# A change to a kernel

A Trainium2 kernel in raw Bass. Each change is traced through the code before it is run; then its result is given, and at the end why.

## The inputs

From the reference program:

~~~python
kernel_name = 'mk_lm_tower_d2_tok_ids256_r4_1a3ced'
~~~

The reference program's inputs, by name, type and shape:

~~~text
x: int32 [8, 512]
L0_tok_emb_byte: float32 [64, 64]
L0_tok_hash_tables: float32 [4, 1024, 64]
L0_tok_Wq: float32 [64, 64]
L0_tok_bq: float32 [64]
L0_tok_conv_w: float32 [64, 1, 4]
L0_tok_conv_b: float32 [64]
L0_tok_Win: float32 [132, 128]
L0_tok_b_in: float32 [128]
L0_tok_Wg: float32 [128, 32]
L0_tok_bg: float32 [32]
L0_tok_Wi: float32 [128, 32]
L0_tok_bi: float32 [32]
L0_tok_Wo: float32 [32, 128]
L0_tok_bo: float32 [128]
L0_tok_ln_g: float32 [128]
L0_tok_ln_b: float32 [128]
L0_tok_mlp_w: float32 [3, 128, 128]
L0_tok_mlp_b: float32 [3, 128]
L0_tok_Wout: float32 [128, 64]
L0_tok_bout: float32 [64]
L0_attn_Wq: float32 [64, 64]
L0_attn_bq: float32 [64]
L0_attn_Wk: float32 [64, 64]
L0_attn_bk: float32 [64]
L0_attn_Wv: float32 [64, 64]
L0_attn_bv: float32 [64]
L0_attn_Wo: float32 [64, 64]
L0_attn_bo: float32 [64]
L0_attn_shift_logits: float32 [4, 4]
L0_attn_alibi_slope: float32 [4]
L0_ffn_W1: float32 [64, 256]
L0_ffn_b1: float32 [256]
L0_ffn_Wg: float32 [256, 8]
L0_ffn_bg: float32 [8]
L0_ffn_Wd: float32 [8, 256, 64]
L0_ffn_bd: float32 [8, 64]
L1_attn_Wqkv: float32 [64, 1536]
L1_attn_bqkv: float32 [1536]
L1_attn_W0: float32 [512, 64]
L1_attn_b0: float32 [64]
L1_ffn_Wq_pk: float32 [64, 512]
L1_ffn_pk_keys: float32 [2, 64, 8, 32]
L1_ffn_Wq: float32 [64, 512]
L1_ffn_keys_table: float32 [32768, 64]
L1_ffn_values_table: float32 [32768, 64]
L1_ffn_Wo: float32 [512, 64]
~~~

## The kernel

This version passes the check below. Parts that the changes do not touch are left out, as marked.

~~~python
from contextlib import ExitStack
import concourse.bass as bass
from concourse import mybir
F32 = mybir.dt.float32
BF16 = mybir.dt.bfloat16
I32 = mybir.dt.int32
U32 = mybir.dt.uint32
ALU = mybir.AluOpType
ACT = mybir.ActivationFunctionType
AX = mybir.AxisListType
P = 128
D = 64
B, T = 8, 512
NTOK = B * T
TT = T // P
# ... lines 16 to 18 left out
        self.eng, self.sem, self.n = eng, sem, 0
    def did(self, ins):
        ins.then_inc(self.sem, 1)
        self.n += 1
        return self.n
    def wait(self, n=None):
        self.eng.wait_ge(self.sem, self.n if n is None else n)
# ... lines 26 to 29 left out
def held(eng, sem, value, passed):
    eng.wait_ge(sem, value)
    eng.sem_inc(passed, 1)
def bc(ap, axis, n):
    a = ap.unsqueeze(axis)
    shape = list(a.shape)
    shape[axis] = n
    return a.broadcast_to(shape)
# ... lines 38 to 48 left out
        ins = dve.tensor_scalar(xn[:, t, :], x[:, t, :], moments[:, t, 0:1], std[:, t:t + 1], ALU.subtract, ALU.mult)
# ... lines 50 to 58 left out
E_TOK, H_TOK, S_TOK, KC, NM, NR = 64, 128, 32, 4, 4, 3
VOCAB, BASE, HASH_MOD = 64, 257, 1024
WINDOWS, MATCH_OFFSETS = (2, 4, 8, 16), (1, 2, 4, 8)
NW, WMAX, CHUNK = len(WINDOWS), 16, 32
# ... lines 63 to 83 left out
        def sb(name, shape, dt=F32):
            return ctx.enter_context(nc.sbuf_tensor("tok_" + name, shape, dt))
# ... lines 86 to 88 left out
        def sem(name):
            sems.append(ctx.enter_context(nc.semaphore("tok_" + name)))
            return sems[-1]
# ... lines 92 to 116 left out
        ident = sb("ident", [P, P])
# ... lines 118 to 207 left out
        R = range(2)
        chars = sb("chars", [VOCAB, 2, T], I32)
        shifted = sb("shifted", [NM, 2, T], I32)
        own = sb("own", [NM, 2, T], I32)
        idx_now = sb("idx_now", [P, 2, TT * NW], I32)
        rows = [sb(f"rows{b}", [P, TT, NW, E_TOK]) for b in R]
# ... lines 214 to 248 left out
        S = {n: sem(n) for n in names.split()}
        dve_steps, pool_passed, pe_passed = sem("dve_steps"), sem("pool_passed"), sem("pe_passed")
# ... lines 251 to 462 left out
FB = 2 * T - P
# ... lines 464 to 467 left out
STACK = len(QPARTS) * DH0
def shifted_attention(nc, w, h_in, h_out):
    with ExitStack() as ctx:
        def sb(name, shape, dt=F32):
            return ctx.enter_context(nc.sbuf_tensor("at0_" + name, shape, dt))
# ... lines 473 to 475 left out
        def sem(name):
            sems.append(ctx.enter_context(nc.semaphore("at0_" + name)))
            return sems[-1]
# ... lines 479 to 484 left out
        wo = sb("wo", [D + 1, D])
# ... lines 486 to 491 left out
        ident = sb("ident", [P, P])
# ... lines 493 to 496 left out
        bias = sb("bias", [P, HEADS0, NSH, FB])
# ... lines 498 to 508 left out
        rest = [sb(f"rest{k}", [STACK, T]) for k in range(2)]
# ... lines 510 to 513 left out
        prob = [sb(f"prob{k}", [P, NSH, T]) for k in range(2)]
        psum_p = [sb(f"psum_p{k}", [P, NSH // 2, T]) for k in range(3)]
        probT = [sb(f"probT{k}", [P, TT, P]) for k in range(2)]
        rowmax = [sb(f"rowmax{k}", [P, NSH // 2]) for k in range(2)]
        negmax = [sb(f"negmax{k}", [P, 1]) for k in range(2)]
# ... lines 519 to 526 left out
        ps_c = ps("ps_c", [P, T])
        ps_v = ps("ps_v", [P, T])
# ... lines 529 to 532 left out
        S = {n: sem(n) for n in names.split()}
        dve_steps, gp_steps = sem("dve_steps"), sem("gp_steps")
        dve_passed, pe_passed, sp_passed = sem("dve_passed"), sem("pe_passed"), sem("sp_passed")
# ... lines 536 to 629 left out
        with nc.Block() as block:
# ... lines 631 to 646 left out
            def _(dve):
# ... lines 648 to 668 left out
                def stacks(k, b, m):
                    dst = kS[b][m // 2][:, PAD0:] if m % 2 else qS[b][m // 2][:, :]
# ... lines 671 to 726 left out
                    dve.sem_inc(S["y_ready"], 1)
# ... lines 728 to 809 left out
            def _(pe):
# ... lines 811 to 833 left out
                def body(i, b, more):
# ... lines 835 to 852 left out
                    def values(u):
                        h = u % HEADS0
                        pe.wait_ge(S["pT_ready"], UNITS * i + u + 1)
                        if u >= 2:
                            pe.wait_ge(S["context_part"], UNITS * i + u - 1)
                        for t in range(TT):
                            mm = pe.matmul([ps_c, ps_v][u % 2][:, u * DH0:(u + 1) * DH0], probT[u % 2][:, t, :], vsum[b][:, t, h * DH0:(h + 1) * DH0],
                                           start=(t == 0), stop=(t == TT - 1))
                        mm.then_inc(S["ctx_ps"], 1)
# ... lines 862 to 885 left out
HEADS1 = 8
PAIRS = HEADS1 // 2
ROWS3 = 3 * NTOK
BD_PARTS = 3
def experts_and_projection(nc, w, w1_, h_in, h_out, qkvT):
    with ExitStack() as ctx:
        def sb(name, shape, dt=F32):
            return ctx.enter_context(nc.sbuf_tensor("exp_" + name, shape, dt))
# ... lines 894 to 896 left out
        def sem(name):
            sems.append(ctx.enter_context(nc.semaphore("exp_" + name)))
            return sems[-1]
        R = range(2)
# ... lines 901 to 912 left out
        ident = sb("ident", [P, P])
# ... lines 914 to 921 left out
        prob = sb("prob", [P, TT, EXPERTS])
# ... lines 923 to 926 left out
        best = sb("best", [P, TT])
# ... lines 928 to 930 left out
        rows = [sb(f"rows{f}", [P, T, 3]) for f in range(PAIRS)]
# ... lines 932 to 934 left out
        ps_r = [ps(f"ps_r{k}") for k in range(3)]
# ... lines 936 to 939 left out
        S = {n: sem(n) for n in names.split()}
        dve_steps, dve_passed, pe_passed, sp_passed = sem("dve_steps"), sem("dve_passed"), sem("pe_passed"), sem("sp_passed")
# ... lines 942 to 1000 left out
        with nc.Block() as block:
# ... lines 1002 to 1005 left out
                sp.sem_inc(S["y_stored"], 32)
# ... lines 1007 to 1033 left out
            def _(dve):
# ... lines 1035 to 1045 left out
                def first():
                    dve.sem_clear(dve_steps)
                    moment(0, 0)
                    normalised(0, 0)
                    transposed(0, xnT[0])
                    s.restart()
                def copy_rows(k, f):
                    dve.wait_ge(stored[f], 16 * k + 16)
                    dve.wait_ge(S["rows_ps"], 12 * k + 3 * f + 1)
                    dve.tensor_copy(rows[f][:, :, 0], ps_r[0][:, :]).then_inc(S["rows_dve"], 1)
                def route(k):
                    dve.wait_ge(S["T_ps"], use_gates(k) + 1)
                    g = ps_T[:, 0:TT * EXPERTS].rearrange("p (t e) -> p t e", e=EXPERTS)
                    s.did(dve.tensor_reduce(pmax[:, :], g, AX.X, ALU.max))
                    s.wait()
                    dve.tensor_tensor(prob[:, :, :], g, bc(pmax[:, :], 2, EXPERTS), ALU.subtract).then_inc(S["T_used"], 1)
                    dve.wait_ge(S["gates_exp"], k + 1)
                    s.did(dve.tensor_reduce(psum_e[:, :], prob[:, :, :], AX.X, ALU.add))
# ... lines 1064 to 1108 left out
                        dve.sem_inc(S["y_ready"], 1)
# ... lines 1110 to 1200 left out
HEADS2, NKEYS, DKEY, TOPK = 8, 64, 32, 16
NKV = NKEYS * NKEYS
GROUPS = 2 * HEADS2
LOW = -3.0e38
# ... lines 1205 to 1213 left out
CANDS = sum((e - a) * n for a, e, n in RUNS)
KV = 2 * D
GSLOTS = 5
UN = TT * HEADS2
class Round:
    def __init__(self, c):
        self.c = c
        self.par = c % 2
        self.dia = c < B - 1
        self.mix = 0 <= c < B
        self.cau = c >= 1
    def at(self, each, offset):
        return each * self.c + offset
    def chosen(self, t):
        return 0 <= 4 * self.c + t + 2 < B * TT
    def compared(self, t):
        return 0 <= 4 * self.c + t + 3 < B * TT
    def front_uses(self, t):
        if self.c < 0:
            return t + 3 * max(0, t - 1)
        each = 3 if not self.dia else 4
        return self.at(16, 13 + each * t)
def rounds(eng, body):
    for c in range(-1, B + 1):
        body(Round(c))
# ... lines 1239 to 1252 stand in the diff
            return ctx.enter_context(nc.sbuf_tensor("sq_" + name, shape, dt))
        def ps(name):
            return ctx.enter_context(nc.psum_tensor("sq_" + name, [P, 512], F32))
        sems = []
        def sem(name):
# ... lines 1258 to 1272 stand in the diff
        stats = sb("stats", [P, 6])
        moments = sb("moments", [P, 2])
# ... lines 1275 to 1280 left out
        wq = sb("wq", [D, HEADS2 * D])
        head_base_i = sb("head_base_i", [P, HEADS2], I32)
        head_base = sb("head_base", [P, HEADS2])
        cand_id_i = sb("cand_id_i", [P, CANDS], I32)
# ... lines 1285 to 1296 stand in the diff
        is_cand = [sb(f"is_cand{k}", [P, TOPK, CANDS]) for k in R]
        row_f = sb("row_f", [P, HEADS2, TOPK])
        row = [sb(f"row{b}", [P, HEADS2, TOPK], I32) for b in range(3)]
        weight = [sb(f"weight{b}", [P, HEADS2, TOPK]) for b in range(3)]
        wsum = sb("wsum", [P, HEADS2])
        rows = [sb(f"rows{k}", [P, TOPK, KV]) for k in range(GSLOTS)]
        qT = [sb(f"qT{b}", [P, PAIRS, T]) for b in R]
        kv = [sb(f"kv{b}", [P, TT, 2, HEADS2, D]) for b in R]
        future = sb("future", [P, P])
        wo = sb("wo", [P, PAIRS, D])
        c_x = sb("c_x", [P, TT, D])
        kT = sb("kT", [P, PAIRS, T])
        c_negmax, c_sums, c_inv = (sb("c_" + n, [P, UN]) for n in ("negmax", "sums", "inv"))
        prob = [sb(f"prob{k}", [P, T]) for k in R]
        probT = [sb(f"probT{k}", [P, T]) for k in R]
        out = [sb(f"out{k}", [P, HEADS2, D]) for k in R]
        outT = sb("outT", [P, PAIRS, P])
        y = sb("y", [P, TT, D])
        ps_d = [ps(f"ps_d{k}") for k in R]
        ps_v = ps("ps_v")
        ps_f = ps("ps_f")
        ps_c = [ps(f"ps_c{k}") for k in R]
# ... lines 1319 to 1329 stand in the diff
            @block.sync
            def _(sp):
                for dst, src in ((wpkT, "Wq_pkT"), (keysT, "keysT")):
                    sp.dma_start(dst[:, :, :], w2[src]).then_inc(loaded, 16)
# ... lines 1334 to 1354 left out
            def _(pe):
                pe.wait_ge(loaded, 32)
                for g in range(GROUPS):
                    if g == 8:
                        pe.wait_ge(dve_made, 1)
                    mm = pe.matmul(ps_f[0:D, (g % 8) * NKEYS:(g % 8 + 1) * NKEYS], wpkT[:, g, :], keysT[:, g, :], start=True, stop=True)
                    if g % 8 == 7:
                        mm.then_inc(pe_made, 1)
            @block.vector
# ... lines 1364 to 1369 stand in the diff
                for half in R:
                    dve.wait_ge(pe_made, half + 1)
                    dve.tensor_copy(wsim[:, half * 512:(half + 1) * 512], ps_f[0:D, :]).then_inc(dve_made, 1)
# ... lines 1373 to 1390 stand in the diff
                            sp.wait_ge(mid_stored[t], r.at(16, 16))
# ... lines 1392 to 1402 stand in the diff
                sp.wait_ge(S["y_stored"], 16 * (B + 1))
            @block.gpsimd
            def _(pool):
                def body(r):
# ... lines 1407 to 1413 stand in the diff
                            pool.indirect_dma_start(rows[r.at(UN, j) % GSLOTS][:, k, :], None, w2["table"],
                                                    bass.IndirectOffsetOnAxis(row[(4 * r.c + t) % 3][:, h, k:k + 1], 0)).then_inc(gathered[r.at(UN, j) % GSLOTS], 16)
                rounds(pool, body)
            @block.tensor
            def _(pe):
                pe.sem_inc(S["d_exp"], 2)
                pe.sem_inc(S["d_vals_used"], 1)
                pe.sem_inc(S["f_used"], 1)
                pe.sem_inc(S["c_scores"], 1)
                pe.sem_inc(S["c_probs"], 2)
                pe.sem_inc(S["t_used"], 1)
                pe.sem_inc(S["o_used"], 1)
                pe.sem_inc(S["mix_used"], 1)
# ... lines 1427 to 1439 stand in the diff
                        f = slice((h % 2) * D, (h % 2 + 1) * D)
# ... lines 1441 to 1474 stand in the diff
                            pe.wait_ge(S["d_vals_used"], r.at(TT, TT + (u + 1) // HEADS2 + 1))
                        pe.wait_ge(S["rows_weighted"], r.at(UN, u + 1))
                        slot = rows[r.at(UN, u) % GSLOTS]
                        for g in range(TOPK // 4):
                            mm = pe.matmul(ps_v[:, :], ident[:, :], slot[:, 4 * g:4 * g + 4, :].rearrange("p k c -> p (k c)"), start=(g == 0), stop=(g == TOPK // 4 - 1))
                        mm.then_inc(S["mix_ps"], 1)
                    if r.cau:
                        pe.wait_ge(S["q_ready"], r.at(TT, 0))
                        held(pe, S["kv_ready"], r.at(1, 0), pe_passed)
                        for f in range(PAIRS):
                            pe.wait_ge(S["t_used"], t_at(f + 1))
                            for t in range(TT):
                                mm = pe.transpose(ps_t[:, t * P:(t + 1) * P], kv[1 - r.par][:, t, 0, 2 * f:2 * f + 2, :].rearrange("p h c -> p (h c)"), ident[:, :])
                            mm.then_inc(S["t_ps"], 1)
# ... lines 1489 to 1497 stand in the diff
                        if r.cau:
                            if j + 1 < UN:
# ... lines 1500 to 1506 stand in the diff
                            pe.wait_ge(S["f_used"], r.front_uses(t) + h - 1)
                            if h < 4:
                                mm = pe.matmul(ps_f[:, :], x, wsim[:, (h - 2) * 512:(h - 1) * 512], start=True, stop=True)
                            else:
# ... lines 1511 to 1516 stand in the diff
                            pe.wait_ge(S["d_vals_used"], r.at(TT, TT + t + 1))
# ... lines 1518 to 1533 stand in the diff
                    if r.cau:
# ... lines 1535 to 1546 stand in the diff
                                w_ = (t + 1) * P
                                act.wait_ge(S["c_max"], r.at(UN, j + 1 - UN))
                                act.activation(prob[j % 2][:, 0:w_], ps_c[j % 2][:, 0:w_], ACT.Exp, bias=c_negmax[:, j:j + 1],
                                               accum_out=c_sums[:, j:j + 1]).then_inc(S["c_probs"], 1)
                            if 1 <= j <= UN:
# ... lines 1552 to 1559 stand in the diff
                            n = tile % TT
                            act.wait_ge(S["f_ps"], r.front_uses(t) + h - 1)
                            if h < 4:
                                if h == 2:
                                    act.wait_ge(S["sim_used"], tile + 1)
                                ins = act.activation(sim[tile % 2][:, (h - 2) * HEADS2:(h - 1) * HEADS2, :], ps_f[:, :].rearrange("p (g k) -> p g k", k=NKEYS), ACT.Copy)
# ... lines 1566 to 1568 left out
                                    act.sem_inc(S["sim_ready"], 1)
                            else:
                                past(act, S["c_scores"], r.at(UN, 8 * t + 1 - UN))
                                half = tile // TT % 2
                                act.activation(qT[half][:, :, n * P:(n + 1) * P], ps_f[:, :].rearrange("p (f t) -> p f t", t=P), ACT.Copy,
                                               scale=float(D) ** -0.5).then_inc(S["f_used"], 1)
                                act.wait_ge(S["f_used"], r.front_uses(t) + 4)
                                act.sem_inc(S["q_ready"], 1)
                        if j < UN and h == 6 and r.chosen(t):
# ... lines 1578 to 1580 left out
                            act.activation(wt[:, :, :], wt[:, :, :], ACT.Exp).then_inc(S["weight_exp"], 1)
                        if j < UN and h == 7 and r.dia:
                            a = d_attn[:, t * HEADS1:(t + 1) * HEADS1]
                            act.wait_ge(S["d_pre"], r.at(TT, TT + t + 1))
                            act.activation(a, a, ACT.Exp).then_inc(S["d_attn"], 1)
                            act.wait_ge(S["moments_ready"], r.at(TT, TT + t + 1))
# ... lines 1587 to 1594 stand in the diff
                                act.wait_ge(S["weight_ready"], r.at(TT, t + 1))
                            n = r.at(UN, j)
                            act.wait_ge(gathered[n % GSLOTS], 16 * TOPK * (n // GSLOTS + 1))
                            slot = rows[n % GSLOTS]
# ... lines 1599 to 1627 stand in the diff
                    dve.wait_ge(S["d_vals"], r.at(TT, TT + t + 1))
                    dve.tensor_tensor(weighted[:, :, :], ps_v[:, :].rearrange("p (h o) -> p h o", o=D), bc(d_attn[:, units], 2, D), ALU.mult).then_inc(S["d_vals_used"], 1)
                    dve.wait_ge(S["d_vals_used"], r.at(TT, TT + t + 2))
# ... lines 1631 to 1641 stand in the diff
                    dve.wait_ge(S["moments_ready"], r.at(TT, TT + t + 1))
                    dve.wait_ge(S["std_ready"], r.at(TT, TT + t + 1))
                    s.did(dve.reciprocal(std[:, :], std[:, :]))
                    past(dve, S["f_ps"], r.front_uses(t))
                    s.wait()
# ... lines 1647 to 1684 stand in the diff
                def table_rows(heads):
                    for h in heads:
# ... lines 1687 to 1700 stand in the diff
                            s.wait()
                            dve.sem_inc(S["sim_used"], 1)
                    elif piece in (4, 5):
                        next8(range(8 * (piece - 4), 8 * (piece - 3)), top, top_at, sim_rest)
# ... lines 1705 to 1713 stand in the diff
                    elif piece in (10, 11, 12, 13):
                        s.wait()
# ... lines 1716 to 1722 stand in the diff
                        s.did(dve.reciprocal(wsum[:, :], wsum[:, :]))
                        s.wait()
                        dve.tensor_tensor(weight[b][:, :, :], weight[b][:, :, :], bc(wsum[:, :], 2, TOPK), ALU.mult).then_inc(S["weight_ready"], 1)
                def store_mix(r, u):
                    t, h = divmod(u, HEADS2)
                    dve.wait_ge(S["mix_ps"], r.at(UN, u + 1))
                    dve.tensor_reduce(kv[r.par][:, t, :, h, :], ps_v[:, :].rearrange("p (k m c) -> p m c k", k=4, m=2), AX.X, ALU.add).then_inc(S["mix_used"], 1)
                    if u == UN - 1:
                        dve.wait_ge(S["mix_used"], r.at(UN, UN + 1))
                        dve.sem_inc(S["kv_ready"], 1)
                def causal_max(r, u):
# ... lines 1734 to 1759 stand in the diff
                        if j < UN and r.chosen(t) and 2 * h < 15:
# ... lines 1761 to 1773 stand in the diff
                    s.restart()
                rounds(dve, body)
# ... lines 1776 to 1782 left out
def build(nc, a, out):
    outs = [nc.dram_tensor(f"h{n}", (NTOK, D), F32, kind="Internal").ap() for n in range(4)] + [out]
    tok = {k[7:]: v for k, v in a.items() if k.startswith("L0_tok_")}
    xpad = nc.dram_tensor("chars_padded", (B, WMAX + T), I32, kind="Internal").ap()
# ... lines 1787 to 1790 left out
    qkvT = nc.dram_tensor("qkvT", (PAIRS, P, ROWS3), F32, kind="Internal").ap()
# ... lines 1792 to 1823 left out
~~~

## The check

Each version is built for the chip and then run in the instruction-level simulator with its race detector on. The run must end, and the outputs must be finite and agree with the reference within bounds. A version can fail by a data race, a semaphore race, a deadlock, NaN or inf, wrong values, a read of memory that it has not written, or a refusal by the build. The simulator fills memory that was never written with NaN and refuses most reads of bytes that still belong to an earlier tile. The race detector takes semaphore waits and drains, with what follows from them, as order. Queue order serves between TensorE's matmuls and transposes, except in the row-tile case below; on another engine it does not order a compute instruction's write after an earlier compute instruction's read, whatever the distance. It also counts as data races, when nothing orders them, two engines on one PSUM bank and 32-partition quadrant, reads included; two matmuls from different row tiles of one tiling mode into one bank and quadrant; and two Pool instructions in which different Q7 cores both read or both write the same 16 partitions, the cores being counted from each operand's start partition. A wait on an engine's compute instruction covers its earlier compute instructions. Most reads of SBUF or PSUM bytes last written under another tensor's name are refused, padding included.

## Change 1, to the kernel above

~~~diff
--- before.py
+++ after.py
@@ -1239,14 +1239,18 @@
 def past(eng, sem, value):
     if not isinstance(value, int) or value > 0:
         eng.wait_ge(sem, value)
-def idx_probs(u):
-    return PAIRS + u + max(0, (u - 1) // HEADS2)
-def idx_outs(t):
-    return PAIRS + min(8 * t + 9, UN) + t
-TUSES = PAIRS + UN + TT
-OUSES = UN + TT
-def idx_values(u):
-    return u + u // HEADS2
+def transposed_uses():
+    at, n = {}, PAIRS
+    for j in range(UN + 4):
+        if 1 <= j <= UN:
+            at["prob", j - 1] = n
+            n += 1
+        if j >= 10 and j % HEADS2 == 2:
+            at["out", j // HEADS2 - 1] = n
+            at["y", j // HEADS2 - 1] = n + 1
+            n += 2
+    return at, n
+T_AT, TUSES = transposed_uses()
 def sequence_pipeline(nc, w1, w2, qkvT, h_in, h_mid, h_out):
     with ExitStack() as ctx:
         def sb(name, shape, dt=F32):
@@ -1258,15 +1262,17 @@
             sems.append(ctx.enter_context(nc.semaphore("sq_" + name)))
             return sems[-1]
         R = range(2)
-        SCALE = float(D) ** -0.5
         ident = sb("ident", [P, P])
         eps = sb("eps", [P, 1])
         w0 = sb("w0", [P, PAIRS, 2 * D])
         b0 = sb("b0", [P, D])
-        d_q, d_k, d_v = (sb("d_" + n, [P, PAIRS, T]) for n in "qkv")
-        d_x = sb("d_x", [P, TT, D])
-        d_negmax, d_bias, d_diag, d_sums, d_attn = (sb("d_" + n, [P, UN]) for n in ("negmax", "bias", "diag", "sums", "attn"))
-        diag_out = [sb(f"diag_out{k}", [P, P]) for k in R]
+        d_q = [sb(f"d_q{k}", [P, PAIRS, T]) for k in R]
+        d_k = [sb(f"d_k{k}", [P, PAIRS, P]) for k in R]
+        d_v = [sb(f"d_v{k}", [P, PAIRS, P]) for k in R]
+        d_x = [sb(f"d_x{k}", [P, TT, D]) for k in R]
+        d_negmax, d_sums, d_attn = (sb("d_" + n, [P, UN]) for n in ("negmax", "sums", "attn"))
+        d_prod = sb("d_prod", [P, PAIRS, P])
+        head_sum = sb("head_sum", [P, 2])
         exp_out = [sb(f"exp_out{k}", [P, T]) for k in R]
         weighted = sb("weighted", [P, HEADS1, D])
         mid = sb("mid", [P, TT, D])
@@ -1285,12 +1291,10 @@
         cand_id = sb("cand_id", [P, CANDS])
         sim = [sb(f"sim{b}", [P, GROUPS, NKEYS]) for b in R]
         sim_rest = sb("sim_rest", [P, GROUPS, NKEYS])
-        top = sb("top", [P, GROUPS, TOPK])
+        tops = sb("tops", [P, 2, 2, HEADS2, TOPK])
         top_at = sb("top_at", [P, GROUPS, TOPK], U32)
-        top_at_f = sb("top_at_f", [P, GROUPS, TOPK])
-        cand = sb("cand", [P, HEADS2, CANDS])
+        cands = sb("cands", [P, 2, HEADS2, CANDS])
         cand_rest = sb("cand_rest", [P, HEADS2, CANDS])
-        cand_row = sb("cand_row", [P, HEADS2, CANDS])
         best = sb("best", [P, HEADS2, TOPK])
         best_at = sb("best_at", [P, HEADS2, TOPK], U32)
         best_at_f = sb("best_at_f", [P, HEADS2, TOPK])
@@ -1319,11 +1323,12 @@
         ps_t = ps("ps_t")
         ps_o = ps("ps_o")
         loaded, gp_made, dve_made, pe_made, zeroed = sem("loaded"), sem("gp_made"), sem("dve_made"), sem("pe_made"), sem("zeroed")
-        names = ("d_in d_used d_scores d_bias d_exp d_pre d_attn d_vals d_vals_used mid_ready "
+        names = ("d_q_in d_q_scaled d_scores d_bias d_exp d_prod_ready d_dots d_pre d_attn d_vals d_vals_used mid_ready "
                  "moments_ready std_ready xn_ready f_ps f_used sim_ready sim_used best_centred weight_exp row_ready "
-                 "mix_used weight_ready rows_weighted mix_ps q_ready kv_ready c_in c_used c_scores c_max c_probs t_ps t_used o_ps o_used y_ready y_stored")
+                 "mix_used weight_ready rows_weighted mix_ps q_ready kv_ready c_in c_used c_scores c_max c_probs t_ps t_used c_vals o_used y_ready y_stored")
         S = {n: sem(n) for n in names.split()}
         mid_stored = [sem(f"mid_stored{t}") for t in range(TT)]
+        d_kv_in = [sem(f"d_kv_in{k}") for k in R]
         dve_steps, sp_passed, dve_passed, pe_passed, pool_passed = (sem(n) for n in ("dve_steps", "sp_passed", "dve_passed", "pe_passed", "pool_passed"))
         gathered = [nc.alloc_semaphore(f"sq_gathered{k}") for k in range(GSLOTS)]
         with nc.Block() as block:
@@ -1364,6 +1369,9 @@
             def _(dve):
                 dve.memset(w0[:, :, :], 0.0).then_inc(zeroed, 1)
                 dve.memset(eps[:, :], EPS)
+                for half in R:
+                    for column in R:
+                        dve.memset(head_sum[half * D:(half + 1) * D, column:column + 1], float(half == column))
                 dve.wait_ge(gp_made, 4)
                 dve.tensor_copy(head_base[:, :], head_base_i[:, :])
                 dve.tensor_copy(cand_id[:, :], cand_id_i[:, :])
@@ -1373,18 +1381,19 @@
         with nc.Block() as block:
             @block.sync
             def _(sp):
-                for name in ("d_used", "c_used"):
-                    sp.sem_inc(S[name], 1)
+                sp.sem_inc(S["c_used"], 1)
                 for t in range(TT):
                     sp.sem_inc(mid_stored[t], 16)
                 sp.sem_inc(S["y_stored"], 16)
+                def load_q(q):
+                    src = qkvT[:, :, q * T:(q + 1) * T].rearrange("f p t -> p f t")
+                    sp.dma_start(d_q[q % 2][:, :, :], src).then_inc(S["d_q_in"], 16)
+                    sp.dma_start(d_x[q % 2][:, :, :], h_in[q * T:(q + 1) * T, :].rearrange("(t p) d -> p t d", p=P)).then_inc(S["d_q_in"], 16)
+                def load_kv(n):
+                    for m, dst in ((1, d_k), (2, d_v)):
+                        src = qkvT[:, :, m * NTOK + n * P:m * NTOK + (n + 1) * P].rearrange("f p t -> p f t")
+                        sp.dma_start(dst[n % 2][:, :, :], src).then_inc(d_kv_in[n % 2], 16)
                 def body(r):
-                    if r.dia:
-                        sp.wait_ge(S["d_used"], r.at(1, 2))
-                        for m, dst in enumerate((d_q, d_k, d_v)):
-                            src = qkvT[:, :, bass.ds(r.at(T, T + m * NTOK), T)].rearrange("f p t -> p f t")
-                            sp.dma_start(dst[:, :, :], src).then_inc(S["d_in"], 16)
-                        sp.dma_start(d_x[:, :, :], h_in[bass.ds(r.at(T, T), T), :].rearrange("(t p) d -> p t d", p=P)).then_inc(S["d_in"], 16)
                     if r.cau:
                         held(sp, S["c_used"], r.at(1, 0), sp_passed)
                         for t in range(TT):
@@ -1392,11 +1401,20 @@
                         sp.dma_start(c_x[:, :, :], h_mid[bass.ds(r.at(T, -T), T), :].rearrange("(t p) d -> p t d", p=P)).then_inc(S["c_in"], 16)
                     if r.dia:
                         for t in range(TT):
-                            sp.wait_ge(S["mid_ready"], r.at(TT, TT + t + 1))
+                            n = r.at(TT, TT + t)
+                            if n + 2 < B * TT:
+                                sp.wait_ge(S["d_vals"], n + 1)
+                                load_kv(n + 2)
+                            sp.wait_ge(S["mid_ready"], n + 1)
                             sp.dma_start(h_mid[bass.ds(r.at(T, T + t * P), P), :], mid[:, t, :]).then_inc(mid_stored[t], 16)
+                            if t == 0 and n + TT < B * TT:
+                                load_q(n // TT + 1)
                     if r.cau:
                         sp.wait_ge(S["y_ready"], r.at(1, 0))
                         sp.dma_start(h_out[bass.ds(r.at(T, -T), T), :].rearrange("(t p) d -> p t d", p=P), y[:, :, :]).then_inc(S["y_stored"], 16)
+                load_q(0)
+                load_kv(0)
+                load_kv(1)
                 rounds(sp, body)
                 for t in range(TT):
                     sp.wait_ge(mid_stored[t], 16 * (B + 1))
@@ -1407,7 +1425,7 @@
                     for j in range(UN if r.mix else 0):
                         t, h = divmod(j, HEADS2)
                         if h == 0:
-                            held(pool, S["row_ready"], r.at(TT, t + 1), pool_passed)
+                            pool.wait_ge(S["row_ready"], r.at(TT, t + 1))
                         if r.at(UN, j) >= GSLOTS:
                             pool.wait_ge(S["mix_ps"], r.at(UN, j + 1) - GSLOTS)
                         for k in range(TOPK):
@@ -1427,13 +1445,16 @@
                 def body(r):
                     def t_at(n):
                         return r.at(TUSES, n - TUSES)
-                    def o_at(n):
-                        return r.at(OUSES, n - OUSES)
                     def diagonal_scores(u):
                         t, h = divmod(u, HEADS1)
+                        n = r.at(TT, TT + t)
                         f = slice((h % 2) * D, (h % 2 + 1) * D)
+                        if u == 0:
+                            pe.wait_ge(S["d_q_scaled"], PAIRS * (n // TT + 1))
+                        if h == 0:
+                            pe.wait_ge(d_kv_in[n % 2], 32 * (n // 2 + 1))
                         pe.wait_ge(S["d_exp"], r.at(UN, UN + u + 1))
-                        pe.matmul(ps_d[u % 2][:, :], d_k[f, h // 2, t * P:(t + 1) * P], d_q[f, h // 2, :],
+                        pe.matmul(ps_d[u % 2][:, :], d_k[n % 2][f, h // 2, :], d_q[n // TT % 2][f, h // 2, :],
                                   start=True, stop=True).then_inc(S["d_scores"], 1)
                     def causal_scores(u):
                         t, h = divmod(u, HEADS2)
@@ -1441,34 +1462,33 @@
                         pe.wait_ge(S["c_probs"], r.at(UN, u + 1 - UN))
                         q = qT[1 - r.par][f, h // 2, t * P:(t + 1) * P]
                         own = slice(t * P, (t + 1) * P)
-                        if t:
-                            pe.matmul(ps_c[u % 2][:, 0:t * P], q, kT[f, h // 2, 0:t * P], start=True, stop=True)
-                        pe.matmul(ps_c[u % 2][:, own], q, kT[f, h // 2, own], start=True, stop=False)
+                        pe.matmul(ps_c[u % 2][:, 0:(t + 1) * P], q, kT[f, h // 2, 0:(t + 1) * P], start=True, stop=False)
                         pe.matmul(ps_c[u % 2][:, own], ident[:, :], future[:, :], start=False, stop=True).then_inc(S["c_scores"], 1)
                     def causal_transposes(u):
                         pe.wait_ge(S["c_probs"], r.at(UN, u + 3 - UN))
-                        pe.wait_ge(S["t_used"], t_at(idx_probs(u) + 1))
+                        pe.wait_ge(S["t_used"], t_at(T_AT["prob", u] + 1))
                         for k in range(u // HEADS2 + 1):
                             mm = pe.transpose(ps_t[:, k * P:(k + 1) * P], prob[u % 2][:, k * P:(k + 1) * P], ident[:, :])
                         mm.then_inc(S["t_ps"], 1)
                     def causal_values(u):
                         t, h = divmod(u, HEADS2)
-                        pe.wait_ge(S["t_used"], t_at(idx_probs(u) + 2))
-                        pe.wait_ge(S["o_used"], o_at(idx_values(u) + 1))
+                        pe.wait_ge(S["t_used"], t_at(T_AT["prob", u] + 2))
+                        if h == 0:
+                            pe.wait_ge(S["o_used"], r.at(TT, t + 1 - TT))
                         for k in range(t + 1):
-                            mm = pe.matmul(ps_o[:, 0:D], probT[u % 2][:, k * P:(k + 1) * P], kv[1 - r.par][:, k, 1, h, :],
+                            mm = pe.matmul(ps_o[:, h * D:(h + 1) * D], probT[u % 2][:, k * P:(k + 1) * P], kv[1 - r.par][:, k, 1, h, :],
                                            start=(k == 0), stop=(k == t))
-                        mm.then_inc(S["o_ps"], 1)
+                        mm.then_inc(S["c_vals"], 1)
                     def causal_projection(t):
-                        pe.wait_ge(S["t_used"], t_at(idx_outs(t) + 1))
-                        pe.wait_ge(S["o_used"], o_at(idx_values(8 * t + 7) + 2))
+                        pe.wait_ge(S["t_used"], t_at(T_AT["out", t] + 1))
+                        pe.wait_ge(S["o_used"], r.at(TT, t + 2 - TT))
                         for f in range(PAIRS):
                             mm = pe.transpose(ps_t[:, f * P:(f + 1) * P], out[t % 2][:, 2 * f:2 * f + 2, :].rearrange("p h c -> p (h c)"), ident[:, :])
                         mm.then_inc(S["t_ps"], 1)
-                        pe.wait_ge(S["t_used"], t_at(idx_outs(t) + 2))
+                        pe.wait_ge(S["t_used"], t_at(T_AT["out", t] + 2))
                         for f in range(PAIRS):
-                            mm = pe.matmul(ps_o[:, 0:D], outT[:, f, :], wo[:, f, :], start=(f == 0), stop=(f == PAIRS - 1))
-                        mm.then_inc(S["o_ps"], 1)
+                            mm = pe.matmul(ps_t[:, 0:D], outT[:, f, :], wo[:, f, :], start=(f == 0), stop=(f == PAIRS - 1))
+                        mm.then_inc(S["t_ps"], 1)
                     def mix(u):
                         pe.wait_ge(S["mix_used"], r.at(UN, u + 1))
                         if r.dia:
@@ -1489,9 +1509,8 @@
                         pe.wait_ge(S["t_used"], t_at(PAIRS + 1))
                         causal_scores(0)
                     if r.dia:
-                        pe.wait_ge(S["d_in"], r.at(64, 128))
                         diagonal_scores(0)
-                    for j in range(UN + 2):
+                    for j in range(UN + 4):
                         t, h = divmod(j, 8)
                         if r.dia and j + 1 < UN:
                             diagonal_scores(j + 1)
@@ -1500,7 +1519,7 @@
                                 causal_scores(j + 1)
                             if 1 <= j <= UN:
                                 causal_transposes(j - 1)
-                            if j >= 2:
+                            if 2 <= j < UN + 2:
                                 causal_values(j - 2)
                         if j < UN and 2 <= h <= 4 and r.compared(t):
                             x = xnT[:, (t + 3) % TT, :]
@@ -1511,6 +1530,12 @@
                                 for f in range(PAIRS):
                                     mm = pe.matmul(ps_f[:, f * P:(f + 1) * P], wq[:, f * P:(f + 1) * P], x, start=True, stop=True)
                             mm.then_inc(S["f_ps"], 1)
+                        if j < UN and h == 6 and r.dia:
+                            pe.wait_ge(S["f_used"], r.front_uses(t) + (3 if r.compared(t) else 0) + 1)
+                            pe.wait_ge(S["d_prod_ready"], r.at(TT, TT + t + 1))
+                            for f in range(PAIRS):
+                                mm = pe.matmul(ps_f[:, 2 * f:2 * f + 2], d_prod[:, f, :], head_sum[:, :], start=True, stop=True)
+                            mm.then_inc(S["d_dots"], 1)
                         if r.mix and 1 <= j <= UN:
                             mix(j - 1)
                         if j < UN and h == 7 and r.dia:
@@ -1518,16 +1543,19 @@
                             if r.mix:
                                 pe.wait_ge(S["mix_used"], r.at(UN, j + 1))
                             for f in range(PAIRS):
-                                mm = pe.matmul(ps_v[:, f * P:(f + 1) * P], d_v[:, f, t * P:(t + 1) * P], w0[:, f, :], start=True, stop=True)
+                                mm = pe.matmul(ps_v[:, f * P:(f + 1) * P], d_v[(4 * r.c + t) % 2][:, f, :], w0[:, f, :], start=True, stop=True)
                             mm.then_inc(S["d_vals"], 1)
                             pe.wait_ge(S["f_used"], r.front_uses(t) + (3 if r.compared(t) else 0) + 1)
                             held(pe, S["xn_ready"], r.at(TT, TT + t + 1), pe_passed)
                             pe.transpose(ps_f[0:D, 0:P], xn[:, :], ident[:, :]).then_inc(S["f_ps"], 1)
-                        if r.cau and j >= 9 and h == 1:
+                        if r.cau and j >= 10 and h == 2:
                             causal_projection(t - 1)
                 rounds(pe, body)
             @block.scalar
             def _(act):
+                def scale_queries(q, f):
+                    act.wait_ge(S["d_q_in"], 32 * (q + 1))
+                    act.activation(d_q[q % 2][:, f, :], d_q[q % 2][:, f, :], ACT.Copy, scale=float(D) ** -0.5).then_inc(S["d_q_scaled"], 1)
                 def body(r):
                     def t_at(n):
                         return r.at(TUSES, n - TUSES)
@@ -1535,12 +1563,14 @@
                         for f in range(PAIRS):
                             act.wait_ge(S["t_ps"], t_at(f + 1))
                             act.activation(kT[:, f, :], ps_t[:, :], ACT.Copy).then_inc(S["t_used"], 1)
-                    for j in range(UN + 2):
+                    for j in range(UN + 4):
                         t, h = divmod(j, 8)
+                        if r.dia and r.c + 2 < B and j in (16, 18, 20, 22):
+                            scale_queries(r.c + 2, (j - 16) // 2)
                         if r.dia and j < UN:
                             act.wait_ge(S["d_bias"], r.at(UN, UN + j + 1))
                             act.wait_ge(S["d_exp"], r.at(UN, UN + j + 1))
-                            act.activation(exp_out[j % 2][:, :], ps_d[j % 2][:, :], ACT.Exp, bias=d_bias[:, j:j + 1], scale=SCALE,
+                            act.activation(exp_out[j % 2][:, :], ps_d[j % 2][:, :], ACT.Exp, bias=d_negmax[:, j:j + 1],
                                            accum_out=d_sums[:, j:j + 1]).then_inc(S["d_exp"], 1)
                         if r.cau:
                             if j < UN:
@@ -1552,8 +1582,8 @@
                                 u = j - 1
                                 w_ = (u // HEADS2 + 1) * P
                                 if u >= 2:
-                                    act.wait_ge(S["o_ps"], r.at(OUSES, idx_values(u - 2) + 1 - OUSES))
-                                act.wait_ge(S["t_ps"], t_at(idx_probs(u) + 1))
+                                    act.wait_ge(S["c_vals"], r.at(UN, u - 1 - UN))
+                                act.wait_ge(S["t_ps"], t_at(T_AT["prob", u] + 1))
                                 act.activation(probT[u % 2][:, 0:w_], ps_t[:, 0:w_], ACT.Copy).then_inc(S["t_used"], 1)
                         if j < UN and 2 <= h <= 4 and r.compared(t):
                             tile = 4 * r.c + t + 3
@@ -1587,8 +1617,8 @@
                             act.activation(std[:, :], moments[:, 1:2], ACT.Sqrt, bias=eps[:, 0:1]).then_inc(S["std_ready"], 1)
                             act.wait_ge(S["f_ps"], r.front_uses(t) + (3 if r.compared(t) else 0) + 1)
                             act.activation(xnT[:, t, :], ps_f[0:D, 0:P], ACT.Copy).then_inc(S["f_used"], 1)
-                        if r.cau and j >= 9 and h == 1:
-                            act.wait_ge(S["t_ps"], t_at(idx_outs(t - 1) + 1))
+                        if r.cau and j >= 10 and h == 2:
+                            act.wait_ge(S["t_ps"], t_at(T_AT["out", t - 1] + 1))
                             act.activation(outT[:, :, :], ps_t[:, :].rearrange("p (f t) -> p f t", t=P), ACT.Copy).then_inc(S["t_used"], 1)
                         if r.mix and j < UN:
                             if h == 0:
@@ -1599,29 +1629,33 @@
                             for k in range(TOPK):
                                 ins = act.activation(slot[:, k, :], slot[:, k, :], ACT.Copy, scale=weight[(4 * r.c + t) % 3][:, h, k:k + 1])
                             ins.then_inc(S["rows_weighted"], 1)
+                for f in range(PAIRS):
+                    scale_queries(0, f)
                 rounds(act, body)
             @block.vector
             def _(dve):
                 s = Steps(dve, dve_steps)
                 dve.sem_inc(S["sim_used"], 2)
                 def diagonal_unit(r, u):
-                    t = u // HEADS1
+                    t, h = divmod(u, HEADS1)
+                    n = r.at(TT, TT + t)
                     dve.wait_ge(S["d_scores"], r.at(UN, UN + u + 1))
-                    s.did(dve.tensor_tensor(diag_out[u % 2][:, :], ps_d[u % 2][:, t * P:(t + 1) * P], ident[:, :], ALU.mult))
-                    s.did(dve.tensor_reduce(d_negmax[:, u:u + 1], ps_d[u % 2][:, :], AX.X, ALU.max, negate=True))
-                    s.wait()
-                    s.did(dve.tensor_reduce(d_diag[:, u:u + 1], diag_out[u % 2][:, :], AX.X, ALU.add))
-                    dve.tensor_scalar(d_bias[:, u:u + 1], d_negmax[:, u:u + 1], SCALE, None, ALU.mult).then_inc(S["d_bias"], 1)
-                    if u % HEADS1 == HEADS1 - 1:
+                    dve.tensor_reduce(d_negmax[:, u:u + 1], ps_d[u % 2][:, :], AX.X, ALU.max, negate=True).then_inc(S["d_bias"], 1)
+                    if h == 4:
+                        dve.wait_ge(S["d_q_scaled"], PAIRS * (n // TT + 1))
+                        dve.wait_ge(d_kv_in[n % 2], 32 * (n // 2 + 1))
+                        dve.tensor_tensor(d_prod[:, :, :], d_q[n // TT % 2][:, :, t * P:(t + 1) * P], d_k[n % 2][:, :, :], ALU.mult).then_inc(S["d_prod_ready"], 1)
+                    if h == HEADS1 - 1:
                         units = slice(u + 1 - HEADS1, u + 1)
-                        s.wait()
+                        dve.wait_ge(S["d_dots"], n + 1)
                         dve.wait_ge(S["d_bias"], r.at(UN, UN + u + 1))
-                        dve.scalar_tensor_tensor(d_attn[:, units], d_diag[:, units], SCALE, d_bias[:, units], ALU.mult, ALU.add).then_inc(S["d_pre"], 1)
+                        dve.tensor_tensor(d_attn[:, units], ps_f[:, 0:HEADS1], d_negmax[:, units], ALU.add).then_inc(S["d_pre"], 1)
                 def diagonal_tile(r, t):
                     units = slice(t * HEADS1, (t + 1) * HEADS1)
                     dve.wait_ge(S["d_attn"], r.at(TT, TT + t + 1))
                     s.did(dve.reciprocal(d_sums[:, units], d_sums[:, units]))
-                    s.did(dve.tensor_tensor(d_x[:, t, :], d_x[:, t, :], b0[:, :], ALU.add))
+                    x = d_x[r.at(1, 1) % 2][:, t, :]
+                    s.did(dve.tensor_tensor(x, x, b0[:, :], ALU.add))
                     s.wait()
                     s.did(dve.tensor_tensor(d_attn[:, units], d_attn[:, units], d_sums[:, units], ALU.mult))
                     s.wait()
@@ -1631,11 +1665,8 @@
                     dve.wait_ge(mid_stored[t], r.at(16, 32))
                     s.did(dve.tensor_reduce(mid[:, t, :], weighted[:, :, :].rearrange("p h o -> p o h"), AX.X, ALU.add))
                     s.wait()
-                    s.did(dve.tensor_tensor(mid[:, t, :], mid[:, t, :], d_x[:, t, :], ALU.add))
-                    s.wait()
-                    dve.sem_inc(S["mid_ready"], 1)
-                    if t == TT - 1:
-                        dve.sem_inc(S["d_used"], 1)
+                    dve.tensor_tensor(mid[:, t, :], mid[:, t, :], x, ALU.add).then_inc(S["mid_ready"], 1)
+                    dve.wait_ge(S["mid_ready"], r.at(TT, TT + t + 1))
                     s.did(dve.bn_stats(stats[:, :], mid[:, t, :]))
                     s.wait()
                     dve.bn_aggr(moments[:, :], stats[:, :]).then_inc(S["moments_ready"], 1)
@@ -1647,38 +1678,39 @@
                     dve.tensor_scalar(xn[:, :], mid[:, t, :], moments[:, 0:1], std[:, 0:1], ALU.subtract, ALU.mult).then_inc(S["xn_ready"], 1)
                 def best8(groups, values, at, source, rest):
                     for g in groups:
-                        ins = dve.max(values[:, g, 0:8], source[:, g, :])
+                        ins = dve.max(values(g)[:, 0:8], source[:, g, :])
                     s.did(ins)
                     s.wait()
                     for g in groups:
-                        dve.match_replace(rest[:, g, :], values[:, g, 0:8], source[:, g, :], LOW)
-                        ins = dve.max_index(at[:, g, 0:8], values[:, g, 0:8], source[:, g, :])
+                        dve.match_replace(rest[:, g, :], values(g)[:, 0:8], source[:, g, :], LOW)
+                        ins = dve.max_index(at[:, g, 0:8], values(g)[:, 0:8], source[:, g, :])
                     s.did(ins)
                 def next8(groups, values, at, rest):
                     s.wait()
                     for g in groups:
-                        ins = dve.max(values[:, g, 8:16], rest[:, g, :])
+                        ins = dve.max(values(g)[:, 8:16], rest[:, g, :])
                     s.did(ins)
                     s.wait()
                     for g in groups:
-                        ins = dve.max_index(at[:, g, 8:16], values[:, g, 8:16], rest[:, g, :])
+                        ins = dve.max_index(at[:, g, 8:16], values(g)[:, 8:16], rest[:, g, :])
                     s.did(ins)
+                def top(g):
+                    return tops[:, g // HEADS2, 0, g % HEADS2, :]
+                def best_of(h):
+                    return best[:, h, :]
                 def candidates():
                     s.wait()
-                    s.did(dve.tensor_copy(top_at_f[:, :, :], top_at[:, :, :]))
-                    s.wait()
-                    second = top_at_f[:, HEADS2:GROUPS, :]
-                    s.did(dve.tensor_scalar(second, second, float(NKEYS), None, ALU.mult))
-                    s.wait()
-                    s.did(dve.tensor_tensor(second, second, bc(head_base[:, :], 2, TOPK), ALU.add))
+                    dve.tensor_copy(tops[:, 0, 1, :, :], top_at[:, 0:HEADS2, :])
+                    s.did(dve.tensor_scalar(tops[:, 1, 1, :, :], top_at[:, HEADS2:GROUPS, :], float(NKEYS), None, ALU.mult))
                     s.wait()
                     at = 0
                     for a0, a1, nb in RUNS:
                         na = a1 - a0
-                        for src, dst in ((top, cand), (top_at_f, cand_row)):
-                            ins = dve.tensor_tensor(
-                                dst[:, :, at:at + na * nb].rearrange("p h (a b) -> p h a b", b=nb),
-                                bc(src[:, 0:HEADS2, a0:a1], 3, nb), bc(src[:, HEADS2:GROUPS, 0:nb], 2, na), ALU.add)
+                        first = tops[:, 0, :, :, a0:a1].rearrange("p v h a -> p (v h) a")
+                        second = tops[:, 1, :, :, 0:nb].rearrange("p v h b -> p (v h) b")
+                        ins = dve.tensor_tensor(
+                            cands[:, :, :, at:at + na * nb].rearrange("p v h (a b) -> p (v h) a b", b=nb),
+                            bc(first, 3, nb), bc(second, 2, na), ALU.add)
                         at += na * nb
                     s.did(ins)
                     s.wait()
@@ -1687,14 +1719,14 @@
                         eq = is_cand[h % 2][:, :, :]
                         s.did(dve.tensor_tensor(eq, bc(cand_id[:, :], 1, TOPK), bc(best_at_f[:, h, :], 2, CANDS), ALU.is_equal))
                         s.wait()
-                        s.did(dve.tensor_tensor(eq, eq, bc(cand_row[:, h, :], 1, TOPK), ALU.mult))
+                        s.did(dve.tensor_tensor(eq, eq, bc(cands[:, 1, h, :], 1, TOPK), ALU.mult))
                         s.wait()
                         s.did(dve.tensor_reduce(row_f[:, h, :], eq, AX.X, ALU.add))
                 def choose(r, t, piece):
                     tile = 4 * r.c + t + 2
                     b = tile % 3
                     if piece == 0:
-                        held(dve, S["sim_ready"], tile + 1, dve_passed)
+                        dve.wait_ge(S["sim_ready"], tile + 1)
                     if piece < 4:
                         best8(range(4 * piece, 4 * piece + 4), top, top_at, sim[tile % 2], sim_rest)
                         if piece == 3:
@@ -1705,9 +1737,9 @@
                     elif piece == 6:
                         candidates()
                     elif piece in (7, 8):
-                        best8(range(4 * (piece - 7), 4 * (piece - 6)), best, best_at, cand, cand_rest)
+                        best8(range(4 * (piece - 7), 4 * (piece - 6)), best_of, best_at, cands[:, 0], cand_rest)
                     elif piece == 9:
-                        next8(range(HEADS2), best, best_at, cand_rest)
+                        next8(range(HEADS2), best_of, best_at, cand_rest)
                         dve.tensor_tensor(weight[b][:, :, :], best[:, :, :], best[:, :, 0:1].broadcast_to([P, HEADS2, TOPK]), ALU.subtract).then_inc(S["best_centred"], 1)
                         s.wait()
                         s.did(dve.tensor_copy(best_at_f[:, :, :], best_at[:, :, :]))
@@ -1716,7 +1748,7 @@
                         table_rows(range(2 * (piece - 10), 2 * (piece - 9)))
                     elif piece == 14:
                         s.wait()
-                        dve.tensor_copy(row[b][:, :, :], row_f[:, :, :]).then_inc(S["row_ready"], 1)
+                        dve.tensor_tensor(row[b][:, :, :], row_f[:, :, :], bc(head_base[:, :], 2, TOPK), ALU.add).then_inc(S["row_ready"], 1)
                         dve.wait_ge(S["weight_exp"], tile + 1)
                         s.did(dve.tensor_reduce(wsum[:, :], weight[b][:, :, :], AX.X, ALU.add))
                         s.wait()
@@ -1734,26 +1766,24 @@
                     w_ = (u // HEADS2 + 1) * P
                     dve.wait_ge(S["c_scores"], r.at(UN, u + 2 - UN))
                     dve.tensor_reduce(c_negmax[:, u:u + 1], ps_c[u % 2][:, 0:w_], AX.X, ALU.max, negate=True).then_inc(S["c_max"], 1)
-                def causal_normalise(r, u):
-                    t, h = divmod(u, HEADS2)
-                    dve.wait_ge(S["o_ps"], r.at(OUSES, idx_values(u) + 1 - OUSES))
-                    s.did(dve.reciprocal(c_inv[:, u:u + 1], c_sums[:, u:u + 1]))
-                    s.wait()
-                    dve.tensor_scalar(out[t % 2][:, h, :], ps_o[:, 0:D], c_inv[:, u:u + 1], None, ALU.mult).then_inc(S["o_used"], 1)
+                def causal_normalise(r, t):
+                    units = slice(t * HEADS2, (t + 1) * HEADS2)
+                    dve.wait_ge(S["c_vals"], r.at(UN, (t + 1) * HEADS2 - UN))
+                    s.did(dve.reciprocal(c_inv[:, units], c_sums[:, units]))
+                    s.wait()
+                    dve.tensor_tensor(out[t % 2][:, :, :], ps_o[:, :].rearrange("p (h c) -> p h c", c=D), bc(c_inv[:, units], 2, D), ALU.mult).then_inc(S["o_used"], 1)
                 def causal_tile(r, t):
                     if t == 0:
                         dve.wait_ge(S["c_in"], r.at(16, 0))
                         dve.wait_ge(S["y_stored"], r.at(16, 0))
-                    dve.wait_ge(S["o_ps"], r.at(OUSES, idx_values(8 * t + 7) + 2 - OUSES))
-                    dve.tensor_tensor(y[:, t, :], ps_o[:, 0:D], c_x[:, t, :], ALU.add).then_inc(S["o_used"], 1)
+                    dve.wait_ge(S["t_ps"], r.at(TUSES, T_AT["y", t] + 1 - TUSES))
+                    dve.tensor_tensor(y[:, t, :], ps_t[:, 0:D], c_x[:, t, :], ALU.add).then_inc(S["t_used"], 1)
                     if t == TT - 1:
-                        dve.wait_ge(S["o_used"], r.at(OUSES, 1))
+                        dve.wait_ge(S["t_used"], r.at(TUSES, 1))
                         dve.sem_inc(S["y_ready"], 1)
                         dve.sem_inc(S["c_used"], 1)
                 def body(r):
-                    if r.dia:
-                        held(dve, S["d_in"], r.at(64, 128), dve_passed)
-                    for j in range(UN + 2):
+                    for j in range(UN + 4):
                         t, h = divmod(j, 8)
                         if r.dia and j < UN:
                             diagonal_unit(r, j)
@@ -1761,13 +1791,13 @@
                             choose(r, t, 2 * h)
                         if r.cau and j < UN:
                             causal_max(r, j)
-                        if r.cau and j >= 2:
-                            causal_normalise(r, j - 2)
                         if j < UN and r.chosen(t) and 2 * h + 1 < 14:
                             choose(r, t, 2 * h + 1)
                         if r.mix and 1 <= j <= UN:
                             store_mix(r, j - 1)
                         if r.cau and j >= 9 and h == 1:
+                            causal_normalise(r, t - 1)
+                        if r.cau and j >= 10 and h == 2:
                             causal_tile(r, t - 1)
                         if r.dia and j < UN and h == 7:
                             diagonal_tile(r, t)
~~~

### Trace

1. Hunks in order.
- `idx_*` and `OUSES` become `T_AT, TUSES`. The diagonal loads split into two-deep `d_q`, `d_k`, `d_v`, `d_x`; `d_prod` and `head_sum` are new; `diag_out`, `d_bias`, `d_diag` go. `top`/`top_at_f` become `tops`, and `cand`/`cand_row` become `cands`.
- Semaphores: `d_q_in`, `d_q_scaled`, `d_prod_ready`, `d_dots`, `c_vals`, `d_kv_in[2]` arrive; `d_in`, `d_used`, `o_ps` go.
- SP gets `load_q`/`load_kv`. Pool and DVE lose some `held`.
- PE: scores from the new buffers, one wide causal score matmul, eight heads in `ps_o`, projection in `ps_t`, dots in `ps_f`.
- ACT: `scale_queries`. DVE: new diagonal, candidate, normalise and tile code. Loops run to `UN + 4`.

2. Space. `d_q/k/v` were 3*8 KiB and are now 16+4+4 KiB. `d_x` adds 1 KiB and `d_prod` 2 KiB; `diag_out` frees 1 KiB and two small tensors free 256 B. `tops` and `cands` match what they replace. Growth is under 2 KiB.

3. Count of `ps_t` uses. `transposed_uses`: PAIRS=4, 32 probs, 4 outs, 4 ys, so TUSES=44. At j=10 prob 9 is numbered, then out 0, then y 0; PE at j=10 runs `causal_transposes(9)`, `causal_values(8)`, `causal_projection(0)`, the same order. Use k waits `t_used` >= k+1 (one initial). The y matmul waits `T_AT["out"]+2`, which is y's index +1. Last is y 3 at index 43; DVE waits `r.at(TUSES, 1)` = 44c+1 = 1+44c increments. Increments now come from ACT and DVE. Can either meet the other's threshold? Each use is issued only after every earlier use is released, so the count is serial.

4. `ps_o`. Eight heads each use `start=(k == 0)` in one bank. Per the Trainium skill's PSUM page a start clears bits over the bank but not data, and a head's group ends before the next begins, so finished heads keep their values. Head 0 of tile 1 waits `o_used` >= 4(c-1)+2: the initial one plus `causal_normalise(0)`. DVE reads after `c_vals` >= 8(t+1)+32(c-1). ACT's `probT` overwrite waits `c_vals` >= 32(c-1)+u-1, meaning values(u-2) is done.

5. Deadlock around j=9, 10. DVE at j=9 waits for values(7), PE j=9, needing ACT's copy at j=8. DVE's `store_mix(8)` needs PE `mix(8)` at j=9. PE at j=10 needs `o_used` from DVE j=9. The projection at PE j=10 needs ACT's outT copy at j=10, after ACT's exps, which need DVE's `diagonal_unit(10)` and `causal_max(10)`; both precede `causal_tile(0)` on DVE, and `mix(9)` precedes the projection on PE. j=33 normalises tile 3 and j=34 does its y. No cycle.

6. `out` and `c_inv` reuse. `out[t % 2]` is rewritten after `c_vals` of tile t, issued after projection(t-2). `c_inv` next round: its read increments `o_used`, PE waits that before the projection, and DVE waits the projection's `t_ps`. Ordered.

7. Wide causal score. `start=True, stop=False` over 0:(t+1)P, then ident×future accumulates on `own`, whose bits are set. Columns before `own` are outside the output of the `stop=True` matmul. The skill says last_mm has no effect and a synchronised read mid-group is allowed; DVE waits `c_scores`. Values equal the old ones. A small simulator doubt stays.

8. `load_q`. In round c at t=0, n=4c+4, giving q=c+2 into slot c%2; round c reads slot (c+1)%2. The previous readers (PE scores, `d_prod`, `d_x` in round c-1) are behind `mid_ready` 4c+5. `d_q_in`: q's two DMAs make 32(q+1), and the next load follows a `mid_ready` that derives from ACT's passed waits. First trip: load_q(0), 32; load_q(1) after `mid_ready` 1. ACT in round c at j=16 waits 32(c+3), whose load follows DVE j=7. DVE's `d_x` read follows its `d_q_scaled` wait, and ACT incremented that after 32(q+1), covering both DMAs.

9. `load_kv`. Tiles 0 and 1 are preloaded. Tile n+2 goes in after `d_vals` n+1. d_k[n%2] readers: PE scores up to 8t+7, issued at j=8t+6, and DVE `d_prod`, covered by `d_prod_ready` before `d_dots` before `d_vals`. The `d_v` reader is the `d_vals` matmul itself. The waits 32(n//2+1) on PE and DVE both precede `d_vals`, so later increments cannot meet them. Tile 31 is loaded at n=29; n=30 is skipped. Across rounds, tile 4(c+2) is loaded at t=2 of round c, before SP's `y_ready` wait. Parity: (4c+t)%2 = (4c+4+t)%2.

10. Dots in `ps_f`. PE h=6 waits `f_used` >= front+3+1, so ACT's three reads are done; in round -1, t=0 it is 1, the initial. K=128, M=128, N=2 per pair; `head_sum` is written by DVE in the preceding block, both halves and columns. DVE reads `ps_f[:, 0:HEADS1]` after `d_dots` n+1. The xn transpose over that bank waits `xn_ready`, issued on DVE after that read. `d_prod` is rewritten only after `d_dots` was awaited. One PSUM operand each: legal.

11. Diagonal arithmetic. Queries are scaled once in place, four pairs per q; `d_q_scaled` >= 4(n//4+1). exp(s - max) with `d_negmax`, and `d_attn` = dot - max: same as before. ACT's `ps_d` read waits `d_bias`, after DVE's read of that bank. `d_negmax` RAW on DVE is closed by its `d_bias` wait.

12. Does DVE lose an order with the removed `s.wait()` in `diagonal_unit`? `best8` waits between max and its users, `next8`, `candidates` and pieces 10 to 14 begin with a wait. `wsum`, read by the last op of piece 14, is rewritten a tile later, after piece 0's `s.wait()` on a later step. `stats`, `moments`, `weighted` have their own waits. `mid` now waits `mid_ready` r.at(TT, TT+t+1) before bn_stats.

13. Candidates. `tops` [P,2,2,8,16]: v stride 128 = 8*16, so (v h) merges; `cands` v stride 8*CANDS merges. Operands stay [P,16,na,nb]. Rows are i1+64*i2, and `head_base` is added at piece 14: same sum, exact in fp32. U32 input to a mult is converted to fp32 by the engine. `tensor_copy` lacks `did` but the next op's step covers it. `cands[:, 0]` is a partial index; the skill does not say, but nothing printed forbids it.

14. Plain waits for `held` on `row_ready` and `sim_ready`: no printed line waits on `pool_passed` or `dve_passed`, and thresholds are unchanged.

15. Weighing. No fault was found on any path. The riskiest new access is DVE's read of `ps_f` dots against PE's xn transpose, closed by `held(pe, S["xn_ready"], ...)`; next is the unstopped part of the score bank and hidden line content. The forecast is that it passes.

Verdict before the run: it passes the check (chance of passing: 80 in 100).

### Result

The version passed the check. It also gave the right result on a Trainium2 chip.

## Why change 1 passed

A near version failed with a data race:

~~~text
RaceCondition: Single-core race (core 0)
WRITE(sq_head_sum) without proper synchronization with prior op WRITE(sq_head_sum) which is DVE instruction #2019, but this WRITE is only synchronized with DVE instructions through #2016.
Prior Instruction I-7271 : DVE Memset out=[dt.float32@sq_head_sum_set:[[2, 128], [1, 2]]] mode=Const constant=0 
Current Instruction I-7272 : DVE Memset out=[dt.float32@sq_head_sum_set:[[2, 64], [1, 1]]] mode=Const constant=1065353216  update:S[sq_zeroed]++1
~~~

From that version to this one (the hunks that bear on the fault; 8 others are left out):

~~~diff
--- before.py
+++ after.py
@@ -1370,7 +1370,7 @@
                 dve.memset(w0[:, :, :], 0.0).then_inc(zeroed, 1)
                 dve.memset(eps[:, :], EPS)
-                dve.memset(head_sum[:, :], 0.0)
-                dve.memset(head_sum[0:D, 0:1], 1.0).then_inc(zeroed, 1)
-                dve.memset(head_sum[D:P, 1:2], 1.0).then_inc(zeroed, 1)
+                for half in R:
+                    for column in R:
+                        dve.memset(head_sum[half * D:(half + 1) * D, column:column + 1], float(half == column))
                 dve.wait_ge(gp_made, 4)
                 dve.tensor_copy(head_base[:, :], head_base_i[:, :])
~~~

The place where the near version broke is the setup of `head_sum`. Its four writes are DVE memsets with no wait between them.

`dve.memset(head_sum[half * D:(half + 1) * D, column:column + 1], float(half == column))` writes one quarter each time: partitions 0 to 63 or 64 to 127, column 0 or 1. No byte is written twice, so no order between the four is needed.

The near version wrote `dve.memset(head_sum[:, :], 0.0)` and then `dve.memset(head_sum[0:D, 0:1], 1.0)` over it. The message names that pair. I-7271 writes `[[2, 128], [1, 2]]` with 0, and I-7272 writes `[[2, 64], [1, 1]]` with 1065353216, the bits of 1.0. The earlier write is DVE #2019, while the later one is synchronized only through #2016.

The deciding rule comes from the message: two overlapping DVE writes need a wait or an explicit drain between them, and queue order does not serve.

In this version `d_prod[:, f, :]` against the matrix gives one dot per head of the pair. The 8 other differing hunks are not printed, and the message names only the two writes of `head_sum`.

The trace in hindsight. The forecast was right. Step 10 came nearest to the deciding place. It noted that `head_sum` is written over "both halves and columns", but did not ask whether the four memsets overlap. They do not.

Step 13 is false in "Operands stay [P,16,na,nb]": the replaced code used [P,8,na,nb] over `HEADS2`, and only the new code merges two value kinds by 8 heads into 16.

Step 14 rested partly on left-out lines. Steps 7 and 13 left doubts, on the score columns that see no stop and on the `cands[:, 0]` index. The pass settles both for the simulator, and the right result on the chip agrees with it.

To carry over. When a small constant matrix is built by several memsets on DVE with no waits between them, check that their partition and column ranges are disjoint; a fill followed by an overwrite of part of it is a write-after-write race for this checker.
